# A change to a kernel

A Trainium2 kernel in raw Bass. Each change is traced through the code before it is run; then its result is given, and at the end why.

## The inputs

The reference program's inputs, by name, type and shape:

~~~text
x: float32 [32, 112, 256]
ctx_1024: float32 [32, 375, 256]
g_xattn: float32 [1]
g_ffn: float32 [1]
L0_xattn_Wq: float32 [64, 256]
L0_xattn_bq: float32 [64]
L0_xattn_Wk: float32 [64, 256]
L0_xattn_bk: float32 [64]
L0_xattn_Wv: float32 [256, 256]
L0_xattn_bv: float32 [256]
L0_ffn_Wr: float32 [256, 8]
L0_ffn_norm_w: float32 [8, 256]
L0_ffn_Wg: float32 [8, 256, 512]
L0_ffn_Wu: float32 [8, 256, 512]
L0_ffn_Wd: float32 [8, 512, 256]
L0_ffn_f_norm: float32 [256]
L0_ffn_fWg: float32 [256, 128]
L0_ffn_fWu: float32 [256, 128]
L0_ffn_fWd: float32 [128, 256]
~~~

## The kernel

This version passes the check below. Parts that the changes do not touch are left out, as marked.

~~~python
import numpy as np
import concourse.bass as bass
from concourse import mybir
from contextlib import ExitStack
F32 = mybir.dt.float32
F32R = mybir.dt.float32r
I32 = mybir.dt.int32
U32 = mybir.dt.uint32
ALU = mybir.AluOpType
ACT = mybir.ActivationFunctionType
AX = mybir.AxisListType
B, S, H, C = 32, 112, 256, 375
KC = C // 3
QK = 64
E, F, FB = 8, 512, 128
E2 = E + 2
CAP = 1024
N = B * S
G = 4
UNIT = 256
COLS = E * CAP // 128
FCOLS = 32
TABLE = COLS + FCOLS
UNITS = 48
PAY = 272
W_FB, W_INV, W_NONE = H + E, H + E + 1, H + E + 2
DUMMY = UNIT
LN_EPS, RMS_EPS = 1e-5, 1e-6
class Chain:
    def __init__(self, engine, sem):
        self.engine, self.sem, self.n = engine, sem, 0
    def put(self, ins):
        ins.then_inc(self.sem, 1)
        self.n += 1
    def link(self, ins):
        self.put(ins)
        self.engine.wait_ge(self.sem, self.n)
    def wait(self):
        self.engine.wait_ge(self.sem, self.n)
    def restart(self):
        if self.n:
            self.engine.wait_ge(self.sem, self.n)
            self.engine.sem_clear(self.sem)
            self.n = 0
def settle(engine, sem):
    engine.sem_inc(sem, 1)
class Counts:
    def __init__(self, engine, j):
        self.engine, self.j, self.kept = engine, j, {}
# ... lines 50 to 55 left out
    def wait(self, sem, a, c):
        v = self(a, c)
        if not isinstance(v, int) or v > 0:
            self.engine.wait_ge(sem, v)
def build(nc, x, ctx_rows, g2, wqT, bq, wkT, bk, wvT, bv, wr, norms, wg, wu, wd, fwg, fwu, fwd, out):
    stack = ExitStack()
    with stack:
        def sb(name, shape, dt=F32):
            return stack.enter_context(nc.sbuf_tensor(name, shape, dt))
        def sem(name):
            return stack.enter_context(nc.semaphore(name))
        payload = nc.dram_tensor("payload", [N, PAY], F32).ap()
        ident = sb("ident", [128, 128])
        before = sb("before", [S, S])
        ones = sb("ones", [128, 128])
# ... lines 71 to 73 left out
        iota_f = sb("iota_f", [128, 128])
        rev8 = sb("rev8", [S, E])
        ids = sb("ids", [S, G])
        ids_i = sb("ids_i", [S, G], I32)
        dummy_i = sb("dummy_i", [128, 2], I32)
        dummy_f = sb("dummy_f", [128, 2])
# ... lines 80 to 82 left out
        tg = sb("tg", [128, 2])
        wq_sb = sb("wq_sb", [128, 2, QK])
        wk_sb = sb("wk_sb", [128, 2, QK])
        wv_sb = sb("wv_sb", [128, 2, H])
        wr_sb = sb("wr_sb", [128, 2, E])
        bq_sb = sb("bq_sb", [QK, 1])
        bk_sb = sb("bk_sb", [QK, 1])
        bv_sb = sb("bv_sb", [S, H])
        x_sb = sb("x_sb", [S, 4, H])
        ctx_sb = sb("ctx_sb", [KC, 4, 3, H])
        stat1 = sb("stat1", [S, 2, 6])
# ... lines 94 to 96 left out
        y_sb = sb("y_sb", [S, 2, H])
        yT = sb("yT", [128, 2, S])
        ctxT = sb("ctxT", [128, 2, C])
        kpT = sb("kpT", [QK, C])
        qpT = sb("qpT", [QK, S])
        z_sb = sb("z_sb", [KC, 2, 3, S])
        avT = sb("avT", [128, 2, S])
        xb = sb("xb", [S, 2, H])
        x1 = sb("x1", [S, 2, H])
        stat2 = sb("stat2", [S, 2, 6])
        mv2 = sb("mv2", [S, 2, 2])
# ... lines 108 to 111 left out
        zs = sb("zs", [KC, S])
# ... lines 113 to 125 left out
        carry2 = sb("carry2", [S, E2], F32R)
# ... lines 127 to 141 left out
        lc_i = sb("lc_i", [S, 2, G * 3], I32)
        lc = sb("lc", [S, 2, G * 3])
        hot_lo = sb("hot_lo", [S, G * 3, 128], F32R)
        hot_col = sb("hot_col", [S, G * 3, TABLE], F32R)
        table = sb("table", [128, TABLE])
        gidx_f = sb("gidx_f", [128, TABLE])
        gidx = sb("gidx", [128, TABLE], I32)
        empty = sb("empty", [128, TABLE])
        sidx = sb("sidx", [128, TABLE], I32)
# ... lines 151 to 182 left out
        bank = [stack.enter_context(nc.psum_tensor(f"bank{i}", [128, 512], F32)) for i in range(8)]
        ps_c0, ps_c1 = bank[0], bank[1]
        ps_q, ps_k, ps_s, ps_v, ps_o, ps_r = bank[2:8]
        r_logit = ps_r[0:S, 0:E]
        r_pos = ps_r[0:S, 32:32 + G * E].rearrange("p (g e) -> p g e", e=E)
        r_pos2 = ps_r[0:S, 64:64 + G * E2].rearrange("p (g e) -> p g e", e=E2)
        r_tab = ps_r[:, 128:128 + TABLE]
        r_tot = ps_r[:, 256:256 + E + 2]
        names = ("const_in wts_in w_aff c_gp c_dve c_tanh dve_own act_own pool_own "
                 "st1 rs1_ok y_ok yT_ps c0_ps c1_ps yT_ok c0_ok c1_ok kp_ps qp_ps kp_ok qp_ok s_ps z_ok "
                 "av_ps av_ok o_ps x1_ok st2 rs3_ok h_ok base_ok zs_ok inv_ok inv_rd hT_ps hT_ok lg_ps lg_ok "
                 "top_ok ex_ok pos_ps pos_rd cnt2_ok pos2_ps pos2_rd wd_ok hot_ok tab_ps tab_ok ext_out "
                 "tot_ps plan_ok fill_out raw_gu raw_dn gu_hi gu_split wd_hi wd_split gT_ps gT_hi gT_ok wi_ok hw_ok yo_ok yo_free "
                 "dn_ps settled").split()
        s = {n: sem(n) for n in names}
        x_in = [sem(f"x_in{i}") for i in range(4)]
# ... lines 199 to 209 left out
        LAST = B // G - 1
        N_CONST = 8
        def groups(engine, body, between=None, before_tail=None, first=0, loop=(2, 7), last=LAST + 3):
            for j in range(first, loop[0]):
                body(j)
            if between:
                between()
            with engine.Fori(loop[0], loop[1]) as j:
                body(j)
            if before_tail:
                before_tail()
            for j in range(loop[1], last):
                body(j)
        def there(j, k, off):
            return not isinstance(j, int) or 0 <= G * j + k + off < B
        def group_there(j, off):
            return not isinstance(j, int) or 0 <= j + off <= LAST
        block = stack.enter_context(nc.Block())
        @block.sync
        def _(sp):
            with nc.allow_non_contiguous_dma(reason="small constants"):
                sp.dma_start(gates[:], g2.rearrange("(o a) -> o a", o=1).to_broadcast([128, 2])).then_inc(s["const_in"], 16)
                sp.dma_start(bq_sb[:], bq.rearrange("(p o) -> p o", o=1)).then_inc(s["const_in"], 16)
                sp.dma_start(bk_sb[:], bk.rearrange("(p o) -> p o", o=1)).then_inc(s["const_in"], 16)
                sp.dma_start(bv_sb[:], bv.rearrange("(o a) -> o a", o=1).to_broadcast([S, H])).then_inc(s["const_in"], 16)
            sp.dma_start(wv_sb[:], wvT.rearrange("(k p) d -> p k d", p=128)).then_inc(s["const_in"], 16)
            def load_x(row, slot):
                sp.dma_start(x_sb[:, slot, :], x[bass.ds(row, S), :]).then_inc(x_in[slot], 16)
            def load_ctx(ctx_row, slot):
                sp.dma_start(ctx_sb[0:S, slot],
                             ctx_rows[bass.ds(ctx_row, 3 * S), :].rearrange("(p c) d -> p c d", c=3)).then_inc(ctx_in[slot], 16)
                sp.dma_start(ctx_sb[S:KC, slot],
                             ctx_rows[bass.ds(ctx_row + 3 * S, C - 3 * S), :].rearrange("(p c) d -> p c d", c=3)).then_inc(ctx_in[slot], 16)
# ... lines 243 to 264 left out
            def steps(j):
                n = Counts(sp, j)
                for k in range(4):
                    if there(j, k, 3):
                        n.wait(s["av_ps"], 4, k)
                        load_ctx(G * C * j + (k + 3) * C, (k + 3) % 4)
                        n.wait(s["x1_ok"], 4, k)
                        load_x(G * S * j + (k + 3) * S, (k + 3) % 4)
                    if there(j, k, -1):
                        row = G * S * j + (k - 1) * S
                        p = (k - 1) % 2
                        n.wait(s["h_ok"], 4, k)
                        sp.dma_start(payload[bass.ds(row, S), 0:H], h_sb[:, p, :]).then_inc(h_out[p], 16)
                        n.wait(s["base_ok"], 4, k)
                        sp.dma_start(out[bass.ds(row, S), :], base[:, p, :]).then_inc(base_out[p], 16)
                    if k == 0 and group_there(j, -2):
                        n.wait(s["wd_ok"], 1, -1)
                        with nc.allow_non_contiguous_dma(reason="64 B of weights per token"):
                            sp.dma_start(payload[bass.ds(G * S * (j - 2), G * S), H:PAY].rearrange("(g p) c -> p g c", g=G),
                                         extra[:]).then_inc(s["ext_out"], 16)
            def weights(e):
                if not isinstance(e, int) or e > 0:
                    sp.wait_ge(s["gu_split"], e)
                expert_gate_up(e)
                if not isinstance(e, int) or e > 0:
                    sp.wait_ge(s["wd_split"], e)
                expert_down(e)
# ... lines 292 to 303 left out
        def _(pool):
            own = Chain(pool, s["pool_own"])
            gp = nc.gpsimd
            own.put(gp.memset(ones[:], 1.0))
            own.put(gp.iota(iota_i[:], [[1, 128]], 0, 0))
            own.put(gp.iota(ids_i[:], [[S, G]], 1, 1))
            own.put(gp.iota(dummy_i[:], [[128, 2]], N + 1, 1))
            own.put(gp.memset(exph[:], -0.5))
            own.put(gp.memset(mi3[:], 0.0))
# ... lines 313 to 323 left out
            pool.sem_inc(s["yo_free"], 1)
            pool.sem_inc(s["dn_ps"], 1)
            pool.wait_ge(s["c_tanh"], 3)
            def steps(j):
                n = Counts(pool, j)
                for k in range(4):
                    if there(j, k, 2):
                        p = k % 2
                        n.wait(s["st1"], 4, k + 3)
                        settle(pool, s["settled"])
                        own.link(gp.tensor_scalar(arg1[:, p, :], mv1[:, p, 1:2], 1.0, LN_EPS, ALU.mult, ALU.add))
                        gp.tensor_tensor(rs1[:, p, :], arg1[:, p, :], exph[:], ALU.pow).then_inc(s["rs1_ok"], 1)
                    if there(j, k, 0):
                        n.wait(s["z_ok"], 4, k + 1)
                        n.wait(s["o_ps"], 4, k)
                        own.link(gp.tensor_tensor(zs[:], z_sb[:, k % 2, 0, :], z_sb[:, k % 2, 1, :], ALU.add))
                        gp.tensor_tensor(zs[:], zs[:], z_sb[:, k % 2, 2, :], ALU.add).then_inc(s["zs_ok"], 1)
                    if there(j, k, -1):
                        p = (k - 1) % 2
                        n.wait(s["st2"], 4, k)
                        settle(pool, s["settled"])
                        own.link(gp.tensor_scalar(arg3[:, p, 0:1], mv2[:, p, 1:2], 1.0 + RMS_EPS, RMS_EPS * LN_EPS, ALU.mult, ALU.add))
                        gp.tensor_tensor(rs3[:, p, 0:1], arg3[:, p, 0:1], exph[:], ALU.pow).then_inc(s["rs3_ok"], 1)
                        own.link(gp.tensor_scalar(arg3[:, p, 1:2], mv2[:, p, 1:2], 1.0, LN_EPS, ALU.mult, ALU.add))
                        own.link(gp.tensor_tensor(rs3[:, p, 1:2], arg3[:, p, 1:2], exph[:], ALU.pow))
                        n.wait(s["rs3_ok"], 4, k)
                        own.put(gp.tensor_tensor(rs3[:, p, 2:3], arg3[:, p, 0:1], rs3[:, p, 0:1], ALU.mult))
                        own.put(gp.tensor_tensor(ab[:, p, 2:3], mv2[:, p, 0:1], rs3[:, p, 1:2], ALU.mult))
                        own.link(gp.tensor_scalar(ab[:, p, 0:1], rs3[:, p, 1:2], tg[0:S, 1:2], 1.0, ALU.mult, ALU.add))
                        own.link(gp.tensor_scalar(ab[:, p, 1:2], ab[:, p, 2:3], tg[0:S, 1:2], -1.0, ALU.mult, ALU.mult))
                        n.wait(s["inv_rd"], 4, k - 2)
                        gp.tensor_tensor(inv_t[:, p, :], rs3[:, p, 1:2], rs3[:, p, 2:3], ALU.mult).then_inc(s["inv_ok"], 1)
                        n.wait(base_out[p], 32, 16 * ((k - 1) // 2))
                        settle(pool, s["settled"])
                        gp.tensor_scalar(base[:, p, :], x1[:, p, :], ab[:, p, 0:1], ab[:, p, 1:2], ALU.mult, ALU.add).then_inc(s["base_ok"], 1)
                own.restart()
            for t in range(2):
                pool.wait_ge(s["st1"], t + 1)
                own.link(gp.tensor_scalar(arg1[:, t, :], mv1[:, t, 1:2], 1.0, LN_EPS, ALU.mult, ALU.add))
                gp.tensor_tensor(rs1[:, t, :], arg1[:, t, :], exph[:], ALU.pow).then_inc(s["rs1_ok"], 1)
            own.restart()
            groups(pool, steps)
            pool.wait_ge(s["plan_ok"], 1)
            pool.wait_ge(s["ext_out"], 16 * (B // G))
            pool.wait_ge(s["fill_out"], 16)
            for p in range(2):
                pool.wait_ge(h_out[p], 16 * B // 2)
                pool.wait_ge(base_out[p], 16 * B // 2)
            def gather(u, col):
                own.put(gp.tensor_copy(sidx_u[:, bass.ds(u, 1), :].rearrange("p o c -> p (o c)"), sidx[:, bass.ds(col, 2)]))
                own.link(gp.tensor_copy(gidx_now[:], gidx[:, bass.ds(col, 2)]))
                for i in range(2):
                    gp.indirect_dma_start(out=hg[:, i, :], out_offset=None, in_=payload,
                                          in_offset=bass.IndirectOffsetOnAxis(ap=gidx_now[:, i:i + 1], axis=0)).then_inc(hg_in[i], 16)
# ... lines 378 to 405 left out
                pool.sem_inc(s["yo_free"], 1)
# ... lines 407 to 412 left out
        def _(act_e):
            sc = nc.scalar
            act_e.wait_ge(s["const_in"], 16 * N_CONST)
            sc.activation(tg[:], gates[:], ACT.Tanh).then_inc(s["c_tanh"], 1)
            act_e.wait_ge(s["c_tanh"], 1)
            sc.activation(wv_sb[:], wv_sb[:], ACT.Copy, scale=tg[:, 0:1]).then_inc(s["c_tanh"], 1)
            sc.activation(bv_sb[:], bv_sb[:], ACT.Copy, scale=tg[0:S, 0:1]).then_inc(s["c_tanh"], 1)
            def head(n, k, off):
                c = k + off + 1
                n.wait(s["c1_ps"], 4, c)
                sc.activation(ctxT[:, 1, :], ps_c1[:, 0:C], ACT.Copy).then_inc(s["c1_ok"], 1)
                n.wait(s["yT_ps"], 4, c)
                sc.activation(yT[:], ps_q[:, 0:2 * S].rearrange("p (k q) -> p k q", k=2), ACT.Copy).then_inc(s["yT_ok"], 1)
            def proj(n, k, off):
                c = k + off + 1
                n.wait(s["kp_ps"], 4, c)
# ... lines 429 to 431 left out
            def steps(j):
                n = Counts(act_e, j)
                for k in range(4):
                    if there(j, k, 0):
                        n.wait(s["s_ps"], 4, k + 1)
                        n.wait(s["zs_ok"], 4, k - 1)
                        sc.activation(z_sb[:, k % 2], ps_s[0:KC, 0:3 * S].rearrange("p (c q) -> p c q", c=3),
                                      ACT.Sigmoid, scale=1.0 / float(np.sqrt(QK))).then_inc(s["z_ok"], 1)
                    if there(j, k, -2):
                        n.wait(s["hT_ps"], 4, k - 1)
                        sc.activation(hT[:], ps_v[:, 2 * S:4 * S].rearrange("p (k q) -> p k q", k=2), ACT.Copy).then_inc(s["hT_ok"], 1)
                    if k == 2 and group_there(j, -1):
                        n.wait(s["top_ok"], 1, 0)
                        sc.activation(sg[:, 0, :], expo[:], ACT.Sigmoid)
                        sc.activation(sg[:, 1, :], expo[:], ACT.Sigmoid, scale=-1.0).then_inc(s["ex_ok"], 1)
                    if there(j, k, 0):
                        n.wait(s["av_ps"], 4, k + 1)
                        sc.activation(avT[:], ps_v[:, 0:2 * S].rearrange("p (k q) -> p k q", k=2), ACT.Copy).then_inc(s["av_ok"], 1)
                    if there(j, k, 1):
                        proj(n, k, 1)
                    if there(j, k, 2):
                        head(n, k, 2)
# ... lines 454 to 457 left out
            def split_gate_up(q, count):
                act_e.wait_ge(s["raw_gu"], count(48))
                for k in range(2):
                    sc.activation(wg_sb[q][:, 0, k, :], raw_g[:, k, :], ACT.Copy, scale=raw_n[:, k:k + 1])
                    last = sc.activation(wu_sb[q][:, 0, k, :], raw_u[:, k, :], ACT.Copy, scale=raw_n[:, k:k + 1])
                last.then_inc(s["gu_hi"], 1)
            def split_down(q, count):
                act_e.wait_ge(s["raw_dn"], count(16))
                sc.activation(wd_sb[q][:, 0], raw_d[:], ACT.Copy).then_inc(s["wd_hi"], 1)
# ... lines 467 to 471 left out
            def next_hT(u1):
                act_e.wait_ge(s["gT_ps"], u1)
                sc.activation(hgT[:, 0, :], bank[0][:], ACT.Copy).then_inc(s["gT_hi"], 1)
# ... lines 475 to 502 left out
        def _(dve):
            own = Chain(dve, s["dve_own"])
            v = nc.vector
            dve.sem_inc(s["yo_ok"], 1)
# ... lines 507 to 517 left out
            def stats1(n, k, off):
                slot, p = (k + off) % 4, (k + off) % 2
                n.wait(x_in[slot], 16, 16 * ((k + off) // 4 + 1))
                own.link(v.bn_stats(stat1[:, p, :], x_sb[:, slot, :]))
                v.bn_aggr(mv1[:, p, :], stat1[:, p, :]).then_inc(s["st1"], 1)
            def normal1(n, k, off):
                slot, p = (k + off) % 4, (k + off) % 2
                n.wait(s["rs1_ok"], 4, k + off + 1)
                v.tensor_scalar(y_sb[:, p, :], x_sb[:, slot, :], mv1[:, p, 0:1], rs1[:, p, :],
                                ALU.subtract, ALU.mult).then_inc(s["y_ok"], 1)
            def ctx_half(n, k, off):
                n.wait(s["c0_ps"], 4, k + off + 1)
                v.tensor_copy(ctxT[:, 0, :], ps_c0[:, 0:C]).then_inc(s["c0_ok"], 1)
            def top2():
                rev = rev8[:].unsqueeze(1).to_broadcast([S, G, E])
                own.link(v.tensor_reduce(out=m12[:, 0, :], in_=logit[:], axis=AX.X, op=ALU.max))
                src = logit
                for i in range(2):
                    mx = m12[:, i, :].unsqueeze(2).to_broadcast([S, G, E])
                    own.link(v.tensor_tensor(eq[:], src[:], mx, ALU.is_equal))
                    own.link(v.tensor_tensor(eq[:], eq[:], rev, ALU.mult))
                    own.link(v.tensor_reduce(out=mi3[:, :, i], in_=eq[:], axis=AX.X, op=ALU.max))
                    own.link(v.tensor_tensor(oh[:, :, i, :], rev, mi3[:, :, i:i + 1].to_broadcast([S, G, E]), ALU.is_equal))
                    if i == 0:
                        own.link(v.scalar_tensor_tensor(rest[:], oh[:, :, 0, :], -1e30, logit[:], ALU.mult, ALU.add))
                        own.link(v.tensor_reduce(out=m12[:, 1, :], in_=rest[:], axis=AX.X, op=ALU.max))
                        src = rest
                own.link(v.tensor_tensor(rest[:], logit[:], m12[:, 0, :].unsqueeze(2).to_broadcast([S, G, E]), ALU.subtract))
                own.put(v.tensor_tensor(expo[:].rearrange("p (g e) -> p g e", e=E), rest[:],
                                        inv_g[:].unsqueeze(2).to_broadcast([S, G, E]), ALU.mult))
                own.link(v.tensor_copy(extra[:, :, E + 1], inv_g[:]))
                v.tensor_tensor(cnt[:], oh[:, :, 0, :], oh[:, :, 1, :], ALU.add).then_inc(s["top_ok"], 1)
            def carry_on(total, counts, n_e, ok_sem, n):
                own.link(v.tensor_reduce(out=csum[:, 0:n_e], in_=counts[:].bitcast(F32).rearrange("p g e -> p e g"), axis=AX.X, op=ALU.add))
                own.link(v.tensor_tensor(total[:, 0:n_e], total[:, 0:n_e].bitcast(F32), csum[:, 0:n_e], ALU.add))
            def one_pos(n, src, psem, rsem, dst):
                n.wait(s[psem], 1, 0)
                v.tensor_tensor(pm[:], oh[:], src.unsqueeze(2).to_broadcast([S, G, 2, E]), ALU.mult).then_inc(s[rsem], 1)
                n.wait(s[rsem], 1, 0)
                own.link(v.tensor_reduce(out=dst, in_=pm[:], axis=AX.X, op=ALU.add))
# ... lines 558 to 566 left out
            def slots(n):
# ... lines 568 to 570 left out
                own.link(v.tensor_tensor(slot_i[:].rearrange("p (g c) -> p g c", c=3), cpos[:], pen[:], ALU.add))
                own.put(v.tensor_single_scalar(lc_i[:, 0, :], slot_i[:], 127, ALU.bitwise_and))
                own.link(v.tensor_single_scalar(lc_i[:, 1, :], slot_i[:], 7, ALU.logical_shift_right))
                own.link(v.tensor_copy(lc[:], lc_i[:]))
                n.wait(s["ex_ok"], 1, 0)
                own.link(v.reciprocal(ex[:], sg[:, 1, :]))
                own.link(v.tensor_tensor(ex[:], ex[:], sg[:, 0, :], ALU.mult))
# ... lines 578 to 581 left out
                own.link(v.tensor_scalar(den[:, 0, :], den[:, 1, :], tg[0:S, 1:2], None, ALU.mult))
                v.tensor_tensor(extra[:, :, 0:E], wnum[:], den[:, 0, :].unsqueeze(2).to_broadcast([S, G, E]),
                                ALU.mult).then_inc(s["wd_ok"], 1)
            def hots(n):
                for i in range(G * 3):
                    own.put(v.tensor_scalar(hot_lo[:, i, :], iota_f[0:S, :], lc[:, 0, i:i + 1], None, ALU.is_equal))
                    ins = v.tensor_scalar(hot_col[:, i, :], iota_f[0:S, 0:TABLE], lc[:, 1, i:i + 1], ids[:, i // 3:i // 3 + 1],
                                          ALU.is_equal, ALU.mult)
                    if i < G * 3 - 1:
                        own.put(ins)
                    else:
                        ins.then_inc(s["hot_ok"], 1)
                own.wait()
                n.wait(s["hot_ok"], 1, -1)
            def steps(j):
                n = Counts(dve, j)
                for k in range(4):
                    if there(j, k, 2):
                        stats1(n, k, 2)
                    if there(j, k, -1):
                        p, slot = (k - 1) % 2, (k - 1) % 4
                        n.wait(s["o_ps"], 4, k)
                        own.link(v.scalar_tensor_tensor(xb[:, p, :], bv_sb[:], ps_o[0:S, H:H + 1], x_sb[:, slot, :], ALU.mult, ALU.add))
                        n.wait(s["base_ok"], 4, k - 2)
                        v.tensor_tensor(x1[:, p, :], ps_o[0:S, 0:H], xb[:, p, :], ALU.add).then_inc(s["x1_ok"], 1)
                        n.wait(s["x1_ok"], 4, k)
                        own.link(v.bn_stats(stat2[:, p, :], x1[:, p, :]))
                        v.bn_aggr(mv2[:, p, :], stat2[:, p, :]).then_inc(s["st2"], 1)
                    if k == 1 and group_there(j, -2):
                        n.wait(s["tab_ps"], 1, -1)
                        v.tensor_tensor(table[:], table[:], r_tab, ALU.add).then_inc(s["tab_ok"], 1)
                    if k == 2 and group_there(j, -1):
                        one_pos(n, r_pos, "pos_ps", "pos_rd", pos[:])
                        overflow(n)
                    if k == 3 and group_there(j, -1):
                        n.wait(s["pos2_ps"], 1, 0)
                        own.put(v.tensor_copy(cpos[:, :, 2:3], r_pos2[:, :, E:E + 1]))
                        one_pos(n, r_pos2[:, :, 0:E], "pos2_ps", "pos2_rd", cpos[:, :, 0:2])
                    if there(j, k, 2):
                        normal1(n, k, 2)
                    if there(j, k, -1):
                        n.wait(s["rs3_ok"], 4, k)
                        n.wait(h_out[p], 32, 16 * ((k - 1) // 2))
                        v.tensor_scalar(h_sb[:, p, :], x1[:, p, :], mv2[:, p, 0:1], rs3[:, p, 0:1],
                                        ALU.subtract, ALU.mult).then_inc(s["h_ok"], 1)
                    if k == 2 and group_there(j, -1):
                        carry_on(carry, cnt, E, None, n)
                    if k == 3 and group_there(j, -1):
                        slots(n)
                        carry_on(carry2, cnt2, E2, None, n)
                    if k == 0 and group_there(j, -2):
                        hots(n)
                        own.link(v.tensor_scalar(ids[:], ids[:], float(G * S), None, ALU.add))
                    if there(j, k, -2):
                        p = k % 2
                        n.wait(s["inv_ok"], 4, k - 1)
                        v.tensor_copy(inv_g[:, (k - 2) % 4:(k - 2) % 4 + 1], inv_t[:, p, :]).then_inc(s["inv_rd"], 1)
                        n.wait(s["lg_ps"], 4, k - 1)
                        v.tensor_copy(logit[:, (k - 2) % 4, :], r_logit).then_inc(s["lg_ok"], 1)
                    if there(j, k, 2):
                        ctx_half(n, k, 2)
                    if k == 1 and group_there(j, -1):
                        n.wait(s["lg_ok"], 4, k - 1)
                        n.wait(s["inv_rd"], 4, k - 1)
                        n.wait(s["ext_out"], 16, -16)
                        top2()
                own.restart()
            n = Counts(dve, 0)
            stats1(n, -2, 2)
            stats1(n, -1, 2)
            normal1(n, -2, 2)
            normal1(n, -1, 2)
            ctx_half(n, -2, 2)
            ctx_half(n, -1, 2)
            own.restart()
            def split_gate_up(q, count):
                dve.wait_ge(s["gu_hi"], count)
                for k in range(2):
                    own.put(v.scalar_tensor_tensor(wg_sb[q][:, 1, k, :], raw_g[:, k, :], raw_n[:, k:k + 1],
                                                   wg_sb[q][:, 0, k, :].bitcast(F32), ALU.mult, ALU.subtract))
                    last = v.scalar_tensor_tensor(wu_sb[q][:, 1, k, :], raw_u[:, k, :], raw_n[:, k:k + 1],
                                                  wu_sb[q][:, 0, k, :].bitcast(F32), ALU.mult, ALU.subtract)
                    if k == 0:
                        own.put(last)
                own.wait()
                last.then_inc(s["gu_split"], 1)
            def split_down(q, count):
                dve.wait_ge(s["wd_hi"], count)
                v.tensor_tensor(wd_sb[q][:, 1], raw_d[:], wd_sb[q][:, 0].bitcast(F32), ALU.subtract).then_inc(s["wd_split"], 1)
            def split_first():
                split_gate_up(0, 1)
                split_down(0, 1)
                own.restart()
            groups(dve, steps, between=split_first)
            dve.wait_ge(s["tab_ok"], B // G)
            own.put(v.tensor_scalar(gidx[:], table[:], 1.0, -1.0, ALU.max, ALU.add))
            own.link(v.tensor_scalar(empty[:], table[:], 0.0, None, ALU.is_equal))
            own.link(v.tensor_tensor(empty[:].rearrange("p (u c) -> p u c", c=2), empty[:].rearrange("p (u c) -> p u c", c=2),
                                     dummy_f[:].unsqueeze(1).to_broadcast([128, TABLE // 2, 2]), ALU.mult))
            own.put(v.scalar_tensor_tensor(sidx[:], table[:], -1.0, empty[:], ALU.add, ALU.add))
            dve.wait_ge(s["tot_ps"], 1)
            own.link(v.tensor_scalar(tot_i[:], r_tot[:, 0:E + 1], float(UNIT - 1), None, ALU.add))
            own.link(v.tensor_single_scalar(tot_i[:], tot_i[:], 8, ALU.logical_shift_right))
# ... lines 685 to 696 left out
            dve.sem_inc(s["plan_ok"], 1)
            own.put(v.tensor_scalar(uhot[:, :, 0:1], begun[:, :, 0:1], -1.0, 1.0, ALU.mult, ALU.add))
            own.link(v.tensor_tensor(uhot[:, :, 1:E + 1], begun[:, :, 0:E], begun[:, :, 1:E + 1], ALU.subtract))
            own.restart()
            def weights_of(u, u16):
                for i in range(2):
                    dve.wait_ge(hg_in[i], u16)
                own.link(v.tensor_tensor(w9[:], hg[:, :, H:W_FB + 1], uhot[:, bass.ds(u, 1), :].to_broadcast([128, 2, E + 1]), ALU.mult))
                own.put(v.tensor_reduce(out=w_next[:], in_=w9[:], axis=AX.X, op=ALU.add))
                own.link(v.tensor_reduce(out=w_exp[:], in_=w9[:, :, 0:E], axis=AX.X, op=ALU.add))
                v.tensor_tensor(wi_next[:], w_exp[:], hg[:, :, W_INV], ALU.mult).then_inc(s["wi_ok"], 1)
            def next_hT(u1):
                dve.wait_ge(s["gT_hi"], u1)
                v.tensor_tensor(hgT[:, 1, :], bank[0][:], hgT[:, 0, :].bitcast(F32), ALU.subtract).then_inc(s["gT_ok"], 1)
# ... lines 711 to 761 left out
        def _(pe):
            t = nc.tensor
            def mm(o, l, r, first, last):
                return t.matmul(o, l, r, start=first, stop=last)
            def transposes(n, k, off):
                slot, p, c = (k + off) % 4, (k + off) % 2, k + off + 1
                n.wait(ctx_in[slot], 32, 32 * ((k + off) // 4 + 1))
                for h, bk_ in enumerate((ps_c0, ps_c1)):
                    n.wait(s[f"c{h}_ok"], 4, c - 1)
                    for i in range(3):
                        last = t.transpose(bk_[:, i * KC:(i + 1) * KC], ctx_sb[:, slot, i, h * 128:(h + 1) * 128], ident[0:KC, 0:KC])
                    last.then_inc(s[f"c{h}_ps"], 1)
                n.wait(s["y_ok"], 4, c)
                n.wait(s["qp_ok"], 4, c - 1)
                for h in range(2):
                    last = t.transpose(ps_q[:, h * S:(h + 1) * S], y_sb[:, p, h * 128:(h + 1) * 128], ident[0:S, 0:S])
                last.then_inc(s["yT_ps"], 1)
            def projections(n, k, off):
                c = k + off + 1
                n.wait(s["c0_ok"], 4, c)
                n.wait(s["c1_ok"], 4, c)
                n.wait(s["kp_ok"], 4, c - 1)
                for h in range(2):
                    last = mm(ps_k[0:QK, 0:C], wk_sb[:, h, :], ctxT[:, h, :], h == 0, h == 1)
                last.then_inc(s["kp_ps"], 1)
                n.wait(s["yT_ok"], 4, c)
                for h in range(2):
                    last = mm(ps_q[0:QK, 2 * S:3 * S], wq_sb[:, h, :], yT[:, h, :], h == 0, h == 1)
                last.then_inc(s["qp_ps"], 1)
            def ranks(n, dst, counts, total, n_e, ok, ps):
                n.wait(s[ok], 1, 0)
                mm(dst, before_r[:], counts[:], True, False)
                for i in range(G - 1):
                    mm(dst[:, i + 1:G, :], ones_r[:, 0:S], counts[:, i, :].unsqueeze(1).to_broadcast([S, G - 1 - i, n_e]), False, False)
                mm(dst, ones_r[:, 0:S], total[:, 0:n_e].unsqueeze(1).to_broadcast([S, G, n_e]), False, True).then_inc(s[ps], 1)
            def steps(j):
                n = Counts(pe, j)
                for k in range(4):
                    if there(j, k, 0):
                        n.wait(s["kp_ok"], 4, k + 1)
                        n.wait(s["qp_ok"], 4, k + 1)
# ... lines 803 to 813 left out
                    if there(j, k, -1):
                        p = (k - 1) % 2
                        n.wait(s["av_ok"], 4, k)
                        n.wait(s["x1_ok"], 4, k - 1)
                        for h in range(2):
                            mm(ps_o[0:S, 0:H], avT[:, h, :], wv_sb[:, h, :], h == 0, h == 1)
                        n.wait(s["zs_ok"], 4, k)
                        mm(ps_o[0:S, H:H + 1], zs[:], ones[0:KC, 0:1], True, True).then_inc(s["o_ps"], 1)
                    if there(j, k, 0):
                        slot = k % 4
                        n.wait(s["z_ok"], 4, k + 1)
# ... lines 825 to 829 left out
                        last.then_inc(s["av_ps"], 1)
                    if k > 0 and group_there(j, -2 if k == 1 else -1):
                        n.wait(s["lg_ok"], 4, min(k - 2, B - 4 * j) if isinstance(j, int) else k - 2)
                    if k == 1 and group_there(j, -2):
                        n.wait(s["hot_ok"], 1, -1)
                        for i in range(3 * G):
                            last = mm(r_tab, hot_lo[:, i, :], hot_col[:, i, :], i == 0, i == 3 * G - 1)
                        last.then_inc(s["tab_ps"], 1)
                    if k == 2 and group_there(j, -1):
                        ranks(n, r_pos, cnt, carry, E, "top_ok", "pos_ps")
                    if k == 3 and group_there(j, -1):
                        ranks(n, r_pos2, cnt2, carry2, E2, "cnt2_ok", "pos2_ps")
                    if there(j, k, 1):
                        projections(n, k, 1)
                    if there(j, k, -2):
                        n.wait(s["hT_ok"], 4, k - 1)
                        n.wait(s["lg_ok"], 4, k - 2)
                        if k == 1 and group_there(j, -2):
                            n.wait(s["tab_ok"], 1, -1)
                        if k == 2 and group_there(j, -1):
                            n.wait(s["pos_rd"], 1, 0)
                        if k == 3 and group_there(j, -1):
                            n.wait(s["pos2_rd"], 1, 0)
                        for h in range(2):
                            last = mm(r_logit, hT[:, h, :], wr_sb[:, h, :], h == 0, h == 1)
                        last.then_inc(s["lg_ps"], 1)
                    if there(j, k, 2):
                        transposes(n, k, 2)
            pe.wait_ge(s["c_dve"], 1)
            pe.wait_ge(s["c_tanh"], 3)
            n = Counts(pe, 0)
            transposes(n, -2, 2)
            projections(n, -1, 1)
            transposes(n, -1, 2)
            groups(pe, steps)
            pe.wait_ge(s["tab_ok"], B // G)
            mm(r_tot[:, 0:E + 1], ones[0:S, :], carry2[:, 0:E + 1].bitcast(F32), True, True).then_inc(s["tot_ps"], 1)
            pe.wait_ge(s["plan_ok"], 1)
            def next_hT(u16):
                for i in range(2):
                    pe.wait_ge(hg_in[i], u16)
                    for h in range(2):
                        last = t.transpose(bank[0][:, h * UNIT + i * 128:h * UNIT + (i + 1) * 128],
                                           hg[:, i, h * 128:(h + 1) * 128], ident[:])
                last.then_inc(s["gT_ps"], 1)
# ... lines 875 to 915 left out
def kernel(**inputs):
# ... lines 917 to 935 left out
    args = [nc.dram_tensor(k, v.shape, mybir.dt.from_np(v.dtype), kind="ExternalInput").ap() for k, v in arrays.items()]
    out = nc.dram_tensor("out", [N + DUMMY, H], F32, kind="ExternalOutput").ap()
# ... lines 938 to 941 left out
~~~

## The check

Each version is built for the chip and then run in the instruction-level simulator with its race detector on. The run must end, and the outputs must be finite and agree with the reference within bounds. A version can fail by a data race, a semaphore race, a deadlock, NaN or inf, wrong values, a read of memory that it has not written, or a refusal by the build. The simulator fills memory that was never written with NaN and refuses most reads of bytes that still belong to an earlier tile.

## Change 1, to the kernel above

~~~diff
--- before.py
+++ after.py
@@ -87,7 +87,7 @@
         wr_sb = sb("wr_sb", [128, 2, E])
         bq_sb = sb("bq_sb", [QK, 1])
         bk_sb = sb("bk_sb", [QK, 1])
-        bv_sb = sb("bv_sb", [S, H])
+        bv_sb = sb("bv_sb", [KC, H])
         x_sb = sb("x_sb", [S, 4, H])
         ctx_sb = sb("ctx_sb", [KC, 4, 3, H])
         stat1 = sb("stat1", [S, 2, 6])
@@ -101,7 +101,6 @@
         qpT = sb("qpT", [QK, S])
         z_sb = sb("z_sb", [KC, 2, 3, S])
         avT = sb("avT", [128, 2, S])
-        xb = sb("xb", [S, 2, H])
         x1 = sb("x1", [S, 2, H])
         stat2 = sb("stat2", [S, 2, 6])
         mv2 = sb("mv2", [S, 2, 2])
@@ -187,12 +186,12 @@
         r_pos = ps_r[0:S, 32:32 + G * E].rearrange("p (g e) -> p g e", e=E)
         r_pos2 = ps_r[0:S, 64:64 + G * E2].rearrange("p (g e) -> p g e", e=E2)
         r_tab = ps_r[:, 128:128 + TABLE]
-        r_tot = ps_r[:, 256:256 + E + 2]
+        r_tot = ps_s[:, 0:E + 2]
         names = ("const_in wts_in w_aff c_gp c_dve c_tanh dve_own act_own pool_own "
                  "st1 rs1_ok y_ok yT_ps c0_ps c1_ps yT_ok c0_ok c1_ok kp_ps qp_ps kp_ok qp_ok s_ps z_ok "
                  "av_ps av_ok o_ps x1_ok st2 rs3_ok h_ok base_ok zs_ok inv_ok inv_rd hT_ps hT_ok lg_ps lg_ok "
-                 "top_ok ex_ok pos_ps pos_rd cnt2_ok pos2_ps pos2_rd wd_ok hot_ok tab_ps tab_ok ext_out "
-                 "tot_ps plan_ok fill_out raw_gu raw_dn gu_hi gu_split wd_hi wd_split gT_ps gT_hi gT_ok wi_ok hw_ok yo_ok yo_free "
+                 "top_ok ex_ok pos_ps pos_rd cnt2_ok pos2_ps pos2_rd wd_ok lc_ok hlo_ok hot_ok carried tab_ps tab_ok ext_out "
+                 "tot_ps plan_ok rows_ok fill_out raw_gu raw_dn gu_hi gu_split wd_hi wd_split gT_ps gT_hi gT_ok wi_ok hw_ok yo_ok yo_free "
                  "dn_ps settled").split()
         s = {n: sem(n) for n in names}
         x_in = [sem(f"x_in{i}") for i in range(4)]
@@ -231,7 +230,7 @@
                 sp.dma_start(gates[:], g2.rearrange("(o a) -> o a", o=1).to_broadcast([128, 2])).then_inc(s["const_in"], 16)
                 sp.dma_start(bq_sb[:], bq.rearrange("(p o) -> p o", o=1)).then_inc(s["const_in"], 16)
                 sp.dma_start(bk_sb[:], bk.rearrange("(p o) -> p o", o=1)).then_inc(s["const_in"], 16)
-                sp.dma_start(bv_sb[:], bv.rearrange("(o a) -> o a", o=1).to_broadcast([S, H])).then_inc(s["const_in"], 16)
+                sp.dma_start(bv_sb[:], bv.rearrange("(o a) -> o a", o=1).to_broadcast([KC, H])).then_inc(s["const_in"], 16)
             sp.dma_start(wv_sb[:], wvT.rearrange("(k p) d -> p k d", p=128)).then_inc(s["const_in"], 16)
             def load_x(row, slot):
                 sp.dma_start(x_sb[:, slot, :], x[bass.ds(row, S), :]).then_inc(x_in[slot], 16)
@@ -306,7 +305,7 @@
             gp = nc.gpsimd
             own.put(gp.memset(ones[:], 1.0))
             own.put(gp.iota(iota_i[:], [[1, 128]], 0, 0))
-            own.put(gp.iota(ids_i[:], [[S, G]], 1, 1))
+            own.put(gp.iota(ids_i[:], [[S, G]], 1 - G * S, 1))
             own.put(gp.iota(dummy_i[:], [[128, 2]], N + 1, 1))
             own.put(gp.memset(exph[:], -0.5))
             own.put(gp.memset(mi3[:], 0.0))
@@ -324,6 +323,13 @@
             pool.sem_inc(s["yo_free"], 1)
             pool.sem_inc(s["dn_ps"], 1)
             pool.wait_ge(s["c_tanh"], 3)
+            def hot_rows(n, half):
+                n.wait(s["lc_ok"], 1, -1)
+                part = 3 * G // 2
+                settle(pool, s["settled"])
+                for i in range(half * part, (half + 1) * part):
+                    last = gp.tensor_scalar(hot_lo[:, i, :], iota_f[0:S, :], lc[:, 0, i:i + 1], None, ALU.is_equal)
+                last.then_inc(s["hlo_ok"], 1)
             def steps(j):
                 n = Counts(pool, j)
                 for k in range(4):
@@ -338,6 +344,8 @@
                         n.wait(s["o_ps"], 4, k)
                         own.link(gp.tensor_tensor(zs[:], z_sb[:, k % 2, 0, :], z_sb[:, k % 2, 1, :], ALU.add))
                         gp.tensor_tensor(zs[:], zs[:], z_sb[:, k % 2, 2, :], ALU.add).then_inc(s["zs_ok"], 1)
+                    if k == 0 and group_there(j, -2) and not there(j, k, -1):
+                        hot_rows(n, 0)
                     if there(j, k, -1):
                         p = (k - 1) % 2
                         n.wait(s["st2"], 4, k)
@@ -356,6 +364,10 @@
                         n.wait(base_out[p], 32, 16 * ((k - 1) // 2))
                         settle(pool, s["settled"])
                         gp.tensor_scalar(base[:, p, :], x1[:, p, :], ab[:, p, 0:1], ab[:, p, 1:2], ALU.mult, ALU.add).then_inc(s["base_ok"], 1)
+                        if k == 0 and group_there(j, -2):
+                            hot_rows(n, 0)
+                    if k == 0 and group_there(j, -2):
+                        hot_rows(n, 1)
                 own.restart()
             for t in range(2):
                 pool.wait_ge(s["st1"], t + 1)
@@ -369,6 +381,7 @@
             for p in range(2):
                 pool.wait_ge(h_out[p], 16 * B // 2)
                 pool.wait_ge(base_out[p], 16 * B // 2)
+            pool.wait_ge(s["rows_ok"], 1)
             def gather(u, col):
                 own.put(gp.tensor_copy(sidx_u[:, bass.ds(u, 1), :].rearrange("p o c -> p (o c)"), sidx[:, bass.ds(col, 2)]))
                 own.link(gp.tensor_copy(gidx_now[:], gidx[:, bass.ds(col, 2)]))
@@ -416,9 +429,11 @@
             sc.activation(tg[:], gates[:], ACT.Tanh).then_inc(s["c_tanh"], 1)
             act_e.wait_ge(s["c_tanh"], 1)
             sc.activation(wv_sb[:], wv_sb[:], ACT.Copy, scale=tg[:, 0:1]).then_inc(s["c_tanh"], 1)
-            sc.activation(bv_sb[:], bv_sb[:], ACT.Copy, scale=tg[0:S, 0:1]).then_inc(s["c_tanh"], 1)
+            sc.activation(bv_sb[:], bv_sb[:], ACT.Copy, scale=tg[0:KC, 0:1]).then_inc(s["c_tanh"], 1)
             def head(n, k, off):
                 c = k + off + 1
+                n.wait(s["c0_ps"], 4, c)
+                sc.activation(ctxT[:, 0, :], ps_c0[:, 0:C], ACT.Copy).then_inc(s["c0_ok"], 1)
                 n.wait(s["c1_ps"], 4, c)
                 sc.activation(ctxT[:, 1, :], ps_c1[:, 0:C], ACT.Copy).then_inc(s["c1_ok"], 1)
                 n.wait(s["yT_ps"], 4, c)
@@ -523,11 +538,9 @@
             def normal1(n, k, off):
                 slot, p = (k + off) % 4, (k + off) % 2
                 n.wait(s["rs1_ok"], 4, k + off + 1)
+                n.wait(s["yT_ps"], 4, k + off - 1)
                 v.tensor_scalar(y_sb[:, p, :], x_sb[:, slot, :], mv1[:, p, 0:1], rs1[:, p, :],
                                 ALU.subtract, ALU.mult).then_inc(s["y_ok"], 1)
-            def ctx_half(n, k, off):
-                n.wait(s["c0_ps"], 4, k + off + 1)
-                v.tensor_copy(ctxT[:, 0, :], ps_c0[:, 0:C]).then_inc(s["c0_ok"], 1)
             def top2():
                 rev = rev8[:].unsqueeze(1).to_broadcast([S, G, E])
                 own.link(v.tensor_reduce(out=m12[:, 0, :], in_=logit[:], axis=AX.X, op=ALU.max))
@@ -571,7 +584,8 @@
                 own.link(v.tensor_tensor(slot_i[:].rearrange("p (g c) -> p g c", c=3), cpos[:], pen[:], ALU.add))
                 own.put(v.tensor_single_scalar(lc_i[:, 0, :], slot_i[:], 127, ALU.bitwise_and))
                 own.link(v.tensor_single_scalar(lc_i[:, 1, :], slot_i[:], 7, ALU.logical_shift_right))
-                own.link(v.tensor_copy(lc[:], lc_i[:]))
+                v.tensor_copy(lc[:], lc_i[:]).then_inc(s["lc_ok"], 1)
+            def weights(n):
                 n.wait(s["ex_ok"], 1, 0)
                 own.link(v.reciprocal(ex[:], sg[:, 1, :]))
                 own.link(v.tensor_tensor(ex[:], ex[:], sg[:, 0, :], ALU.mult))
@@ -582,34 +596,39 @@
                 own.link(v.tensor_scalar(den[:, 0, :], den[:, 1, :], tg[0:S, 1:2], None, ALU.mult))
                 v.tensor_tensor(extra[:, :, 0:E], wnum[:], den[:, 0, :].unsqueeze(2).to_broadcast([S, G, E]),
                                 ALU.mult).then_inc(s["wd_ok"], 1)
-            def hots(n):
-                for i in range(G * 3):
-                    own.put(v.tensor_scalar(hot_lo[:, i, :], iota_f[0:S, :], lc[:, 0, i:i + 1], None, ALU.is_equal))
+            def hots(n, part):
+                for i in part:
                     ins = v.tensor_scalar(hot_col[:, i, :], iota_f[0:S, 0:TABLE], lc[:, 1, i:i + 1], ids[:, i // 3:i // 3 + 1],
                                           ALU.is_equal, ALU.mult)
                     if i < G * 3 - 1:
                         own.put(ins)
                     else:
                         ins.then_inc(s["hot_ok"], 1)
-                own.wait()
-                n.wait(s["hot_ok"], 1, -1)
+            def add_table(n):
+                n.wait(s["tab_ps"], 1, -1)
+                v.tensor_tensor(table[:], table[:], r_tab, ALU.add).then_inc(s["tab_ok"], 1)
+            def next_ids(n):
+                own.link(v.tensor_scalar(ids[:], ids[:], float(G * S), None, ALU.add))
             def steps(j):
                 n = Counts(dve, j)
+                tail = isinstance(j, int) and j > LAST
                 for k in range(4):
                     if there(j, k, 2):
                         stats1(n, k, 2)
                     if there(j, k, -1):
                         p, slot = (k - 1) % 2, (k - 1) % 4
                         n.wait(s["o_ps"], 4, k)
-                        own.link(v.scalar_tensor_tensor(xb[:, p, :], bv_sb[:], ps_o[0:S, H:H + 1], x_sb[:, slot, :], ALU.mult, ALU.add))
                         n.wait(s["base_ok"], 4, k - 2)
-                        v.tensor_tensor(x1[:, p, :], ps_o[0:S, 0:H], xb[:, p, :], ALU.add).then_inc(s["x1_ok"], 1)
+                        v.tensor_tensor(x1[:, p, :], ps_o[0:S, 0:H], x_sb[:, slot, :], ALU.add).then_inc(s["x1_ok"], 1)
                         n.wait(s["x1_ok"], 4, k)
                         own.link(v.bn_stats(stat2[:, p, :], x1[:, p, :]))
                         v.bn_aggr(mv2[:, p, :], stat2[:, p, :]).then_inc(s["st2"], 1)
-                    if k == 1 and group_there(j, -2):
-                        n.wait(s["tab_ps"], 1, -1)
-                        v.tensor_tensor(table[:], table[:], r_tab, ALU.add).then_inc(s["tab_ok"], 1)
+                        if k == 0 and tail:
+                            n.wait(s["lc_ok"], 1, -1)
+                            next_ids(n)
+                            hots(n, range(0, 4))
+                    if k == 1 and group_there(j, -2) and not tail:
+                        add_table(n)
                     if k == 2 and group_there(j, -1):
                         one_pos(n, r_pos, "pos_ps", "pos_rd", pos[:])
                         overflow(n)
@@ -629,30 +648,37 @@
                     if k == 3 and group_there(j, -1):
                         slots(n)
                         carry_on(carry2, cnt2, E2, None, n)
-                    if k == 0 and group_there(j, -2):
-                        hots(n)
-                        own.link(v.tensor_scalar(ids[:], ids[:], float(G * S), None, ALU.add))
+                        if tail:
+                            dve.sem_inc(s["carried"], 1)
+                            dve.wait_ge(s["lc_ok"], B // G)
+                            next_ids(n)
+                            hots(n, range(3 * G))
+                        weights(n)
+                    if k == 0 and group_there(j, -2) and not tail:
+                        n.wait(s["lc_ok"], 1, -1)
+                        next_ids(n)
+                        hots(n, range(3 * G))
                     if there(j, k, -2):
                         p = k % 2
                         n.wait(s["inv_ok"], 4, k - 1)
                         v.tensor_copy(inv_g[:, (k - 2) % 4:(k - 2) % 4 + 1], inv_t[:, p, :]).then_inc(s["inv_rd"], 1)
                         n.wait(s["lg_ps"], 4, k - 1)
                         v.tensor_copy(logit[:, (k - 2) % 4, :], r_logit).then_inc(s["lg_ok"], 1)
-                    if there(j, k, 2):
-                        ctx_half(n, k, 2)
+                        if k == 0 and tail:
+                            hots(n, range(4, 3 * G))
                     if k == 1 and group_there(j, -1):
                         n.wait(s["lg_ok"], 4, k - 1)
                         n.wait(s["inv_rd"], 4, k - 1)
                         n.wait(s["ext_out"], 16, -16)
                         top2()
+                        if tail:
+                            add_table(n)
                 own.restart()
             n = Counts(dve, 0)
             stats1(n, -2, 2)
             stats1(n, -1, 2)
             normal1(n, -2, 2)
             normal1(n, -1, 2)
-            ctx_half(n, -2, 2)
-            ctx_half(n, -1, 2)
             own.restart()
             def split_gate_up(q, count):
                 dve.wait_ge(s["gu_hi"], count)
@@ -672,13 +698,7 @@
                 split_gate_up(0, 1)
                 split_down(0, 1)
                 own.restart()
-            groups(dve, steps, between=split_first)
-            dve.wait_ge(s["tab_ok"], B // G)
-            own.put(v.tensor_scalar(gidx[:], table[:], 1.0, -1.0, ALU.max, ALU.add))
-            own.link(v.tensor_scalar(empty[:], table[:], 0.0, None, ALU.is_equal))
-            own.link(v.tensor_tensor(empty[:].rearrange("p (u c) -> p u c", c=2), empty[:].rearrange("p (u c) -> p u c", c=2),
-                                     dummy_f[:].unsqueeze(1).to_broadcast([128, TABLE // 2, 2]), ALU.mult))
-            own.put(v.scalar_tensor_tensor(sidx[:], table[:], -1.0, empty[:], ALU.add, ALU.add))
+            groups(dve, steps, between=split_first, last=LAST + 2)
             dve.wait_ge(s["tot_ps"], 1)
             own.link(v.tensor_scalar(tot_i[:], r_tot[:, 0:E + 1], float(UNIT - 1), None, ALU.add))
             own.link(v.tensor_single_scalar(tot_i[:], tot_i[:], 8, ALU.logical_shift_right))
@@ -697,7 +717,15 @@
             dve.sem_inc(s["plan_ok"], 1)
             own.put(v.tensor_scalar(uhot[:, :, 0:1], begun[:, :, 0:1], -1.0, 1.0, ALU.mult, ALU.add))
             own.link(v.tensor_tensor(uhot[:, :, 1:E + 1], begun[:, :, 0:E], begun[:, :, 1:E + 1], ALU.subtract))
+            add_table(Counts(dve, LAST + 2))
+            dve.wait_ge(s["tab_ok"], B // G)
+            own.put(v.tensor_scalar(gidx[:], table[:], 1.0, -1.0, ALU.max, ALU.add))
+            own.link(v.tensor_scalar(empty[:], table[:], 0.0, None, ALU.is_equal))
+            own.link(v.tensor_tensor(empty[:].rearrange("p (u c) -> p u c", c=2), empty[:].rearrange("p (u c) -> p u c", c=2),
+                                     dummy_f[:].unsqueeze(1).to_broadcast([128, TABLE // 2, 2]), ALU.mult))
+            own.put(v.scalar_tensor_tensor(sidx[:], table[:], -1.0, empty[:], ALU.add, ALU.add))
             own.restart()
+            dve.sem_inc(s["rows_ok"], 1)
             def weights_of(u, u16):
                 for i in range(2):
                     dve.wait_ge(hg_in[i], u16)
@@ -794,8 +822,15 @@
                 for i in range(G - 1):
                     mm(dst[:, i + 1:G, :], ones_r[:, 0:S], counts[:, i, :].unsqueeze(1).to_broadcast([S, G - 1 - i, n_e]), False, False)
                 mm(dst, ones_r[:, 0:S], total[:, 0:n_e].unsqueeze(1).to_broadcast([S, G, n_e]), False, True).then_inc(s[ps], 1)
+            def table_part(n):
+                n.wait(s["hot_ok"], 1, -1)
+                n.wait(s["hlo_ok"], 2, -2)
+                for i in range(3 * G):
+                    last = mm(r_tab, hot_lo[:, i, :], hot_col[:, i, :], i == 0, i == 3 * G - 1)
+                last.then_inc(s["tab_ps"], 1)
             def steps(j):
                 n = Counts(pe, j)
+                tail = isinstance(j, int) and j == LAST + 1
                 for k in range(4):
                     if there(j, k, 0):
                         n.wait(s["kp_ok"], 4, k + 1)
@@ -816,9 +851,9 @@
                         n.wait(s["av_ok"], 4, k)
                         n.wait(s["x1_ok"], 4, k - 1)
                         for h in range(2):
-                            mm(ps_o[0:S, 0:H], avT[:, h, :], wv_sb[:, h, :], h == 0, h == 1)
+                            mm(ps_o[0:S, 0:H], avT[:, h, :], wv_sb[:, h, :], h == 0, False)
                         n.wait(s["zs_ok"], 4, k)
-                        mm(ps_o[0:S, H:H + 1], zs[:], ones[0:KC, 0:1], True, True).then_inc(s["o_ps"], 1)
+                        mm(ps_o[0:S, 0:H], zs[:], bv_sb[:], False, True).then_inc(s["o_ps"], 1)
                     if there(j, k, 0):
                         slot = k % 4
                         n.wait(s["z_ok"], 4, k + 1)
@@ -830,21 +865,21 @@
                         last.then_inc(s["av_ps"], 1)
                     if k > 0 and group_there(j, -2 if k == 1 else -1):
                         n.wait(s["lg_ok"], 4, min(k - 2, B - 4 * j) if isinstance(j, int) else k - 2)
-                    if k == 1 and group_there(j, -2):
-                        n.wait(s["hot_ok"], 1, -1)
-                        for i in range(3 * G):
-                            last = mm(r_tab, hot_lo[:, i, :], hot_col[:, i, :], i == 0, i == 3 * G - 1)
-                        last.then_inc(s["tab_ps"], 1)
+                    if k == 1 and group_there(j, -2) and not tail:
+                        table_part(n)
                     if k == 2 and group_there(j, -1):
                         ranks(n, r_pos, cnt, carry, E, "top_ok", "pos_ps")
                     if k == 3 and group_there(j, -1):
                         ranks(n, r_pos2, cnt2, carry2, E2, "cnt2_ok", "pos2_ps")
+                        if tail:
+                            pe.wait_ge(s["carried"], 1)
+                            mm(r_tot[:, 0:E + 1], ones[0:S, :], carry2[:, 0:E + 1].bitcast(F32), True, True).then_inc(s["tot_ps"], 1)
                     if there(j, k, 1):
                         projections(n, k, 1)
                     if there(j, k, -2):
                         n.wait(s["hT_ok"], 4, k - 1)
                         n.wait(s["lg_ok"], 4, k - 2)
-                        if k == 1 and group_there(j, -2):
+                        if k == 1 and group_there(j, -2) and not tail:
                             n.wait(s["tab_ok"], 1, -1)
                         if k == 2 and group_there(j, -1):
                             n.wait(s["pos_rd"], 1, 0)
@@ -853,6 +888,10 @@
                         for h in range(2):
                             last = mm(r_logit, hT[:, h, :], wr_sb[:, h, :], h == 0, h == 1)
                         last.then_inc(s["lg_ps"], 1)
+                    if tail and k == 1:
+                        pe.wait_ge(s["lg_ok"], B)
+                        table_part(n)
+                        pe.wait_ge(s["tab_ok"], LAST)
                     if there(j, k, 2):
                         transposes(n, k, 2)
             pe.wait_ge(s["c_dve"], 1)
@@ -862,8 +901,6 @@
             projections(n, -1, 1)
             transposes(n, -1, 2)
             groups(pe, steps)
-            pe.wait_ge(s["tab_ok"], B // G)
-            mm(r_tot[:, 0:E + 1], ones[0:S, :], carry2[:, 0:E + 1].bitcast(F32), True, True).then_inc(s["tot_ps"], 1)
             pe.wait_ge(s["plan_ok"], 1)
             def next_hT(u16):
                 for i in range(2):
~~~

### Trace

1. Hunks in order.
 - `bv_sb` grows from S=112 to KC=125 partitions, and `xb` goes.
 - `r_tot` moves from bank 7 (`ps_r`) to bank 4 (`ps_s`).
 - New semaphores: `lc_ok`, `hlo_ok`, `carried`, `rows_ok`.
 - The `bv` DMA fills KC rows, and `ids_i` starts at 1−448.
 - Pool gains `hot_rows` in two halves and a `rows_ok` wait.
 - ACT scales KC rows of `bv_sb`, and `head` copies `ps_c0`.
 - DVE loses `ctx_half` and `xb`; `normal1` waits `yT_ps`; `slots` is split into `slots` and `weights`; `hots` writes only `hot_col`; there are tail variants; the loop ends at `last=LAST + 2`; the gidx/sidx work moves after `plan_ok`.
 - PE gains `table_part`, accumulates the bias in `ps_o`, moves the totals matmul into step 8 and reorders step 8's table.

2. Numbers. LAST=7, and the Fori covers j=2..6. Python trips are 0, 1, 7, 8 (DVE) and 0, 1, 7, 8, 9 (PE, Pool). `Counts.__call__` is left out; its uses fit a·j+c, floored by `v > 0`.

3. Bias. `mm(ps_o[0:S, 0:H], zs[:], bv_sb[:], False, True)` has lhsT [125,112] and rhs [125,256], both fp32, giving Σ zs[c,q]·bv[h]. That is the old column sum times `bv_sb`. The group starts with `h == 0`, and nothing else writes bank 6 before the `zs_ok` wait ends, so no `first_mm` clears its bits midway. `bv_sb` is written by DMA, then by ACT as the third `c_tanh` increment, and `pe.wait_ge(s["c_tanh"], 3)` precedes PE's first read. `tg` has 128 partitions, so `tg[0:KC, 0:1]` is legal. The add reads one PSUM input and `x_sb`, and the slot is reloaded only after `x1_ok`. That path is sound.

4. Does removing `ctx_half` leave `y_sb` unprotected? For token t, `normal1` writes slot t%2, last read by t−2's transpose, whose `yT_ps` count is t−1. The new wait is `4, k + off - 1`, which is t−1. At the prologue it is −1 and 0, so nothing is waited for. Step k needs a PE transpose from step k−2, and that transpose's DVE inputs are all issued earlier, so no cycle forms.

5. `ctxT[:, 0, :]` is now written by ACT after `c0_ps` of token c. PE issues projections(c−1) before transposes(c), and its matmuls complete in program order, so the old reads are finished. PE's `c0_ok` waits see only ACT's increments, since all three DVE calls are gone. In the prologue PE runs transposes(0), then projections(0), which needs `c0_ok` 1, `c1_ok` 1 and `yT_ok` 1. ACT's prologue calls are left out, but the same `head` already supplied `c1_ok` and `yT_ok` there, and now supplies c0 first, in PE's order.

6. `ids`: DVE's `next_ids` now precedes each `hots`. Group 0 (j=2) gets −447+448=1 for its first id, and group 1 gets 449, matching the old sequence. Can `next_ids` overwrite `ids` while earlier `hots` instructions read it? DVE has by then passed `add_table`, which waits `tab_ps`, and PE raised that only after `hot_ok`. In trip 8 `add_table` (`tab_ps` 7, end of k=1) lies between group 6's `hots` and group 7's `next_ids`. Ordered.

7. `lc`, `hot_lo`, `hot_col` across engines. At j=3, DVE k=1 `add_table` waits `tab_ps` 2 (group 1), and k=3 `slots` writes `lc` and raises `lc_ok` to 3. Pool at j=4 waits `lc_ok` 3 and rewrites `hot_lo`. By then PE's reads of group 1 are complete, because `tab_ps` came from its last matmul. `lc` itself is rewritten only after `tab_ps`, which follows `hlo_ok` and `hot_ok`, hence after both readers. `table_part` waits `hlo_ok` 2(j−1), two increments per group, both from Pool. Do earlier rows of a half complete before the marked one? The Trainium skill makes each Q7 a strict FIFO, and an instruction complete only when all eight cores are done, so the last row's completion covers the earlier rows; these rows do not read one another.

8. Pool branches. At j=2..8, k=0, `there(j,k,-1)` holds, so half 0 runs inside that block and half 1 after it. At j=9 it fails (35), so `not there` runs half 0 and then half 1 follows. Each group gets exactly two increments. Pool's `rs3_ok`, `inv_ok` and `base_ok` precede the wait, and DVE's earlier k=3 `slots` needs nothing from Pool beyond trip j−1. No loop of waits. `iota_f` and `lc` reach Pool through `lc_ok`.

9. Trip 8, DVE against PE.
 - DVE k=0: x1 of token 31, `lc_ok` 7, ids, `hot_col` 0..3, h of 31, logits of token 30, `hot_col` 4..11, `hot_ok` 7.
 - PE k=1: `lg_ok` 31, logits of token 31, `lg_ok` 32, `table_part` with `hot_ok` 7 and `hlo_ok` 14, then `tab_ok` 7.
 - DVE k=1: logits copy (`lg_ok` 32), `top2`, `add_table` with `tab_ps` 7.

 `top2` needs `ext_out` 112, the DMA of group 6, fed by `wd_ok` 7 from trip 7. Bank 7 is never touched by both: r_logit is read before r_tab is written, and r_pos follows `tab_ok` 7. Its k=2 and k=3 ranks are separated by `cnt2_ok`, which `overflow` (left out) should raise after `pos_rd`, as the unchanged code already relied on.

10. Trip 8 k=3. `carry_on` ends with a link, so `carried` follows the finished write of `carry2`. PE then writes bank 4 columns 0..8. Bank 4's last reader was ACT's sigmoid of token 31, and PE has waited `z_ok` 32 before the value product. DVE reads `r_tot` after `tot_ps`. `hots` for group 7 runs after `lc_ok` 8, with `hot_col` free by `tab_ps` 7.

11. Ending. PE j=9 waits `hot_ok` 8 and `hlo_ok` 16, then writes r_tab. DVE's r_pos2 reads came before `hot_ok` 8: `one_pos` waits `pos2_rd`, and the third column's copy is a put that later links cover. `add_table(Counts(dve, 9))` waits `tab_ps` 8. PE reaches this matmul before its `plan_ok` wait, so no deadlock. Is `table` settled between the two adds? PE passed `tab_ok` 7 before `tab_ps` 8. Yes.

12. With `plan_ok` early, could Pool read stale `gidx`/`sidx`? `pool.wait_ge(s["rows_ok"], 1)` precedes `gather`, and `own.restart()` drains DVE before `rows_ok`. PE's printed expert work first waits `hg_in`, which follows gathers, so bank 7 is not reused during the last add by any printed line. Other `plan_ok` users are left out.

13. `weights` after `carry_on`: it reads `sg`, `ex`, `den`, `wnum`, and `carry_on` writes only `csum` and `carry2`. Lines 578–581 are left out. `wd_ok` 8 still feeds SP at j=9, and `ext_out` reaches 128.

14. `lc` copy without a link: `hots` waits `lc_ok`, and the next `lc_i` write is far later, past that wait. Pool's `tensor_scalar` reads and writes SBUF only, and its fp32r output holds 0 or 1 exactly. Four more semaphores stay under the 256 on the core, of which some are reserved.

15. Weighing: no printed line yields a fault. The riskiest new access is Pool's rewrite of `hot_lo` against PE's table matmuls, closed by `n.wait(s["lc_ok"], 1, -1)`, because DVE waited `tab_ps` before raising that count. What doubt remains lies in the left-out plan lines and ACT's prologue. The forecast is a pass.

Verdict before the run: it passes the check (chance of passing: 82 in 100).

### Result

The version passed the check.

## Why change 1 passed

A near version failed with a data race:

~~~text
RaceCondition: Single-core race (core 0)
WRITE(y_sb) without proper synchronization with prior op READ(y_sb) which is PE instruction #7, but this WRITE is only synchronized with PE instructions through #0.
Prior Instruction I-2926 :  PE Matmult wait:S[y_ok]>=1 out=[dt.float32@bank2_set:[[512, 128], [1, 112]]] in=[dt.float32@ident_set:[[128, 112], [1, 112]], dt.float32@y_sb_set:[[512, 112], [1, 128]]] start_tensor_calc=True stop_tensor_calc=True is_transpose=True tile_size=(128, 128) tile_position=(0, 0) 
[cut]
~~~

From that version to this one:

~~~diff
--- before.py
+++ after.py
@@ -539,4 +539,5 @@
                 slot, p = (k + off) % 4, (k + off) % 2
                 n.wait(s["rs1_ok"], 4, k + off + 1)
+                n.wait(s["yT_ps"], 4, k + off - 1)
                 v.tensor_scalar(y_sb[:, p, :], x_sb[:, slot, :], mv1[:, p, 0:1], rs1[:, p, :],
                                 ALU.subtract, ALU.mult).then_inc(s["y_ok"], 1)
~~~

The weakest place is `y_sb`, which has two slots. `normal1` for token 2 rewrites slot 0, which PE's transposes of token 0 read.

In the earlier passing kernel DVE also ran `ctx_half`. The prologue call `ctx_half(n, -1, 2)` waited for `c0_ps` 2, which token 1's context transposes raise. PE issues those after token 0's `y_sb` transposes, and the TensorE page says matmuls complete in program order. The change moves that copy to ACT's `head`, so DVE loses the wait.

The added `n.wait(s["yT_ps"], 4, k + off - 1)` restores it: at j=0, k=0, off=2 it waits for 1, raised by the last of token 0's two `y_sb` transposes.

The near version lacks only this line. Its message says the `y_sb` write is unsynchronized with PE #7, a transpose with `wait:S[y_ok]>=1`, so token 0's; the order known reached only #0. The writer is not named; likely it is token 2's `normal1`. From step k=1 on, the `o_ps` wait also covers the slot, because PE issues that matmul after the previous step's transposes; step 0 has no such wait.

The deciding rule, that a reused slot's rewrite must be ordered after its last reader on another engine, is shown by the message for this pair.

The trace in hindsight. The forecast was right. Step 4 decided it: it asked whether dropping `ctx_half` left `y_sb` unprotected and closed that on the `yT_ps` wait, count t−1, which is 1 for token 2. It did not spell out the old cover, `c0_ps` 2. Step 5 inferred ACT's prologue, which is left out; step 9 relied on the left-out `overflow` for `cnt2_ok`; step 12 left other `plan_ok` users open. The run met no fault in these on the simulator; it settles nothing about the chip. Step 15 ranked `hot_lo` riskiest, and its ordering by `lc_ok` after `tab_ps` holds.

To carry over. When work moves from one engine to another, list each wait that leaves with it and check which other buffers it ordered, above all in the first trip, where later waits are still skipped.
